# A change to a kernel

A Trainium2 kernel in raw Bass. Each change is traced through the code before it is run; then its result is given, and at the end why.

## The inputs

From the reference program:

~~~python
kernel_name = 'mk_perceiver_d2_seqx_r8_99e5c0'
~~~

The reference program's inputs, by name, type and shape:

~~~text
x: float32 [16, 64, 128]
ctx_1024: float32 [16, 1601, 128]
mask_Bx1x1xS2_ff0: float32 [16, 1, 1, 1601]
L0_xattn_Wq: float32 [128, 128]
L0_xattn_bq: float32 [128]
L0_xattn_Wk: float32 [128, 128]
L0_xattn_bk: float32 [128]
L0_xattn_Wv: float32 [128, 128]
L0_xattn_bv: float32 [128]
L0_attn_W_Q: float32 [128, 128]
L0_attn_W_K: float32 [128, 128]
L0_attn_W_V: float32 [128, 128]
L0_attn_W_o: float32 [128, 128]
L0_ffn_gate: float32 [128, 8]
L0_ffn_experts_w1: float32 [8, 128, 512]
L0_ffn_experts_w2: float32 [8, 512, 128]
L0_ffn_experts_w3: float32 [8, 128, 512]
L1_xattn_cq_w: float32 [128, 128]
L1_xattn_cq_b: float32 [128]
L1_xattn_ck_w: float32 [128, 128]
L1_xattn_ck_b: float32 [128]
L1_xattn_cv_w: float32 [128, 128]
L1_xattn_cv_b: float32 [128]
L1_xattn_co_w: float32 [128, 128]
L1_xattn_co_b: float32 [128]
L1_xattn_co_g: float32 [128]
L1_xattn_co_be: float32 [128]
L1_xattn_sq_w: float32 [128, 128]
L1_xattn_sq_b: float32 [128]
L1_xattn_sk_w: float32 [128, 128]
L1_xattn_sk_b: float32 [128]
L1_xattn_sv_w: float32 [128, 128]
L1_xattn_sv_b: float32 [128]
L1_xattn_so_w: float32 [128, 128]
L1_xattn_so_b: float32 [128]
L1_xattn_so_g: float32 [128]
L1_xattn_so_be: float32 [128]
L1_xattn_fi_w: float32 [128, 512]
L1_xattn_fi_b: float32 [512]
L1_xattn_fo_w: float32 [512, 128]
L1_xattn_fo_b: float32 [128]
L1_xattn_fo_g: float32 [128]
L1_xattn_fo_be: float32 [128]
L1_attn_key: float32 [256, 2, 128]
L1_attn_value: float32 [256, 2, 128]
L1_attn_in_w: float32 [384, 128]
L1_attn_in_b: float32 [384]
L1_attn_out_w: float32 [128, 128]
L1_attn_out_b: float32 [128]
L1_ffn_W_router: float32 [128, 8]
L1_ffn_b_router: float32 [8]
L1_ffn_W1: float32 [8, 128, 512]
L1_ffn_b1: float32 [8, 512]
L1_ffn_W2: float32 [8, 512, 128]
L1_ffn_b2: float32 [8, 128]
~~~

## The kernel

This version passes the check below. Parts that the changes do not touch are left out, as marked.

~~~python
from contextlib import ExitStack
import concourse.bass as bass
from concourse import mybir
F32 = mybir.dt.float32
F32R = mybir.dt.float32r
U32 = mybir.dt.uint32
ALU = mybir.AluOpType
ACT = mybir.ActivationFunctionType
AX = mybir.AxisListType.X
ABSMAX = bass.bass_isa.ReduceOp.max
BATCH, SEQ, DIM = 16, 64, 128
TOKENS = BATCH * SEQ
PAIRS = TOKENS // 128
HEADS, HD = 16, 8
KEYS = 1601
FULL = KEYS // 128
TAIL = KEYS - FULL * 128
KT = FULL + 1
KPAD = KEYS + 1
CHUNKS = [(0, 512), (512, 512), (1024, 512), (1536, KPAD - 1536)]
ROUNDS = PAIRS // 2
EXPERTS, FF = 8, 512
FC = FF // 128
EPS = 1e-5
QMAX = 127.0
ROUND = 12582912.0
NEG = -1e30
# ... lines 28 to 30 left out
    def __init__(self, sem, steps):
        self.sem, self.at, self.n = sem, {s: k + 1 for k, s in enumerate(steps)}, len(steps)
        assert len(self.at) == self.n
        self.steps, self.next = list(steps), 0
    def done(self, ins, step):
        assert self.steps[self.next] == step, (step, self.steps[self.next])
        self.next = (self.next + 1) % self.n
        ins.then_inc(self.sem, 1)
    def value(self, step, i=0):
        return i * self.n + self.at[step]
def build(nc, A, out, scratch, mask_parts):
    ctx = ExitStack()
    with ctx:
        def sb(name, shape, dt=F32):
            return ctx.enter_context(nc.sbuf_tensor(name, shape, dt))
        def sem(name):
            return ctx.enter_context(nc.semaphore(name))
        PS = ctx.enter_context(nc.psum_tensor("PS", [128, 8 * 512], F32))
        def bank(k, n=512, parts=128):
            return PS[0:parts, 512 * k:512 * k + n]
        consts = sb("consts", [128, C_END])
# ... lines 52 to 57 left out
        W = {}
# ... lines 59 to 69 left out
        COLS = {}
# ... lines 71 to 74 left out
        ROWS = {}
# ... lines 76 to 93 left out
        ctxT = sb("ctxT", [128, 2, KPAD])
# ... lines 95 to 105 left out
        KS = [sb("KS0", [128, 4, KPAD], F32R)[:, :, :],
              sb("KS1", [128, 4, KPAD], F32R)[:, :, :]]
        qh, ql = kh[:, 0:TOKENS], kl[:, 0:TOKENS]
        QS = sb("QS", [128, 4, TOKENS], F32R)
        QB = [sb(f"QB{b}", [128, 1024], F32R) for b in range(2)]
        VA = [value_area.rearrange("p (k h c) -> p k h c", k=KT, h=HEADS // 2),
              early[:, :].rearrange("p (k h c) -> p k h c", k=KT, h=HEADS // 2)]
        PT = sb("PT", [128, 2, 1024])
# ... lines 114 to 134 left out
        split_w = [[[QS[:, 2 * j + k, 512 * part:512 * part + 512] for part in range(2)] for k in range(2)] for j in range(2)]
        one = consts[:, C_ONE:C_ONE + 1]
        wcol = sb("wcol", [128, 2, PAIRS])
        top8 = sb("top8", [128, PAIRS, 8])
        topi = sb("topi", [128, PAIRS, 8], U32)
        gates = sb("gates", [128, 4, PAIRS, 2])
        den = sb("den", [128, PAIRS])
        hot = sb("hot", [128, PAIRS, EXPERTS])
        lg = sb("lg", [128, PAIRS, EXPERTS])
        nat_l1 = ctxT[:, :, :].rearrange("p b k -> p (b k)")
        Q_all, K_all = nat_l1[:, 0:TOKENS], nat_l1[:, TOKENS:2 * TOKENS]
        t_all = nat_l1[:, 2 * TOKENS:3 * TOKENS].rearrange("p (t d) -> p t d", t=PAIRS)
        hid = work_area[:, 0:FC * TOKENS].rearrange("p (c n) -> p c n", c=FC)
        V_all = expert_area[:, 0:2 * TOKENS]
        LANE = [dict(kbd=tail_area[:, 0:2048], pr=tail_area[:, 2048:3072], prT=prT[:, :],
                     values=tail_area[:, 3072:3360], bank=0),
                dict(kbd=PT[:, :, :].rearrange("p a n -> p (a n)"), pr=value_area[:, 0:1024],
                     prT=value_area[:, 1024:2048], values=value_area[:, 2048:2336], bank=4)]
        LANE[0].update(q=qT[:, :], smax=smax[:, :], ssum=ssum[:, :])
        LANE[1].update(q=o_sb[:, :], smax=sb("smax1", [128, HEADS])[:, :], ssum=sb("ssum1", [128, HEADS])[:, :])
        X = ctxT[:, :, :].rearrange("p b k -> p (b k)")[:, 0:3 * TOKENS].rearrange("p (s t) -> p s t", s=3)
        Y_all = PT[:, 0, :].rearrange("p (t d) -> p t d", t=PAIRS)
        WiT = early[:, 0:384].rearrange("p (c n) -> p c n", c=3)
        WoT = early[:, 384:512]
        amax = sb("amax", [128, 8])
        gmax = sb("gmax", [128, 8])
        qscale = sb("qscale", [128, 8])
        qinv = sb("qinv", [128, 8])
        unit = sb("unit", [128, 2])
        blank = sb("blank", [128, 1])
        blank_g = sb("blank_g", [128, 6])
        w_tT = prT[0:EXPERTS, :]
        P = {}
        def progress(name, steps):
            P[name] = Progress(sem(name), steps)
        def at(eng, name, step, i=0):
            eng.wait_ge(P[name].sem, P[name].value(step, i))
        loads = sem("weights_loaded")
        first_loads = sem("first_weights_loaded")
        mask_loaded = sem("mask_loaded")
# ... lines 175 to 178 left out
        def link(ins):
            ins.then_inc(dve_link, 1)
            state["links"] += 1
            nc.vector.wait_ge(dve_link, state["base"] + state["links"])
        def vdone(ins, name, step, i=0):
            P[name].done(ins, step)
            at(nc.vector, name, step, i)
        def in_loop(i, per_round, body):
            base, start = state["base"], state["links"]
            state["base"], state["links"] = base + start + i * per_round, 0
            body()
            assert state["links"] == per_round, (state["links"], per_round)
            state["base"], state["links"] = base, start
        def apart():
            nc.vector.memset(blank[:, :], 0.0)
        def apart_g(n, k):
            if not isinstance(n, int):
                nc.gpsimd.tensor_tensor(blank_g[:, k:k + 1], consts[:, 0:1], consts[:, 0:1], ALU.mult)
        V, T, S, G = nc.vector, nc.tensor, nc.scalar, nc.gpsimd
        def mm(o, l, r, start=True, stop=True, **k):
            return T.matmul(o, l, r, start=start, stop=stop, **k)
        def ln_all_vector(r, src, dst):
# ... lines 201 to 205 left out
            V.wait_ge(ln_stats, 2 * PAIRS * (r + 1))
            V.tensor_scalar(var_all[:, :].unsqueeze(2), mv_all[:, :, 1:2], EPS, None, ALU.add).then_inc(ln_var, 1)
            V.wait_ge(ln_rstd, r + 1)
            for t in range(PAIRS):
                V.tensor_scalar(dst[:, t, :], src[:, t, :], mv_all[:, t, 0:1], rstd_all[:, t:t + 1],
                                ALU.subtract, ALU.mult).then_inc(ln_xn, 1)
            V.wait_ge(ln_xn, PAIRS * (r + 1))
        def ln_all_gpsimd(r):
            G.wait_ge(ln_var, r + 1)
            G.tensor_tensor(rstd_all[:, :], var_all[:, :], minus_half.broadcast_to([128, PAIRS]), ALU.pow).then_inc(ln_rstd, 1)
        def transpose_vector(r):
            for h in range(2):
                V.wait_ge(ln_T, 2 * r + h + 1)
                V.tensor_copy(xT_all[:, 512 * h:512 * h + 512], bank(6 + h)).then_inc(ln_xT, 1)
        def transpose_tensor(r, src):
            for h in range(2):
                for t in range(4):
                    last = T.transpose(PS[:, 512 * (6 + h) + 128 * t:512 * (6 + h) + 128 * t + 128], src[:, 4 * h + t, :], ident)
                last.then_inc(ln_T, 1)
# ... lines 225 to 237 left out
        def transpose_heads():
            for h in range(2):
                for t in range(4):
                    last = T.transpose(PS[:, 512 * (6 + h) + 128 * t:512 * (6 + h) + 128 * t + 128], t_all[:, 4 * h + t, :], ident)
                last.then_inc(heads_T, 1)
        def heads_tensor(st, src, wv):
            for g in range(2 * PAIRS):
                for h in range(2):
                    last = mm(PS[64 * h:64 * h + 64, 2048 + 128 * g:2176 + 128 * g], src[:, 64 * g:64 * g + 64], wv)
            P[st + "_p"].done(last, "V")
            at(T, st + "_v", "V")
            T.wait_ge(sum_columns, 2 * int(st[1]) + 2)
            def scores(i, lane):
                L, n = LANE[lane], str(lane)
                at(T, st + "_k" + n, "kbd", i)
                at(T, st + "_g" + n, "kbd", i)
                for g in range(2):
                    for c in range(2):
                        last = mm(PS[SEQ * g:SEQ * g + SEQ, 512 * (L["bank"] + c):512 * (L["bank"] + c) + 512],
                                  L["q"][:, SEQ * g:SEQ * g + SEQ], L["kbd"][:, 1024 * g + 512 * c:1024 * g + 512 * c + 512])
                P[st + "_s" + n].done(last, "s")
            def two_tiles(i):
                for lane in range(2):
                    L, n = LANE[lane], str(lane)
                    at(T, st + "_a" + n, "exp", i)
                    for b in range(8):
                        last = T.transpose(PS[:, 512 * (L["bank"] + 2) + 128 * b:512 * (L["bank"] + 2) + 128 * b + 128],
                                           L["pr"][:, 128 * b:128 * b + 128], ident)
                    P[st + "_p" + n].done(last, "pT")
                    if not (isinstance(i, int) and i == ROUNDS - 1):
                        scores(i + 1, lane)
                    at(T, st + "_a" + n, "pT", i)
                    for g in range(2):
                        for b in range(8):
                            last = mm(PS[SEQ * g:SEQ * g + SEQ, 512 * (L["bank"] + 2) + 18 * b:512 * (L["bank"] + 2) + 18 * b + 18],
                                      L["prT"][:, 128 * b + SEQ * g:128 * b + SEQ * g + SEQ],
                                      L["values"][:, 144 * g + 18 * b:144 * g + 18 * b + 18])
                    P[st + "_o" + n].done(last, "o")
            for lane in range(2):
                scores(0, lane)
            two_tiles(0)
            with T.Fori(0, ROUNDS - 2) as i:
                two_tiles(i + 1)
            two_tiles(ROUNDS - 1)
        def heads_done(eng, st):
            if st == "a1":
                at(eng, st + "_v", "o")
            else:
                for lane in "01":
                    at(eng, st + "_v" + lane, "o", ROUNDS - 1)
        def attn_scalar(st, scale=1.0):
            with S.Fori(0, PAIRS // 2) as i:
                for lane in range(2):
                    at(S, st + f"_v{lane}", "sub", i)
                    P[st + f"_a{lane}"].done(S.activation(LANE[lane]["pr"], LANE[lane]["pr"], ACT.Exp, scale=scale), "exp")
                    P[st + f"_a{lane}"].done(
                        S.activation(LANE[lane]["values"].rearrange("p (b c) -> p b c", c=18)[:, :, 0:16],
                                     V_all[:, bass.ds(512 * i + 256 * lane, 256)].rearrange("p (b c) -> p b c", c=16),
                                     ACT.Copy), "values")
                    at(S, st + f"_p{lane}", "pT", i)
                    b = 512 * (LANE[lane]["bank"] + 2)
                    P[st + f"_a{lane}"].done(S.activation(LANE[lane]["prT"], PS[:, b:b + 1024], ACT.Copy), "pT")
        def spread_keys(eng, dst, tile, g):
            hm = head_mask.unsqueeze(2).broadcast_to([128, HEADS, SEQ])
            src = K_all[:, bass.ds(128 * tile + SEQ * g, SEQ)].unsqueeze(1).broadcast_to([128, HEADS, SEQ])
            return eng.tensor_tensor(dst[:, 1024 * g:1024 * g + 1024].rearrange("p (h k) -> p h k", h=HEADS), src, hm, ALU.mult)
        def attn_gpsimd(st):
            with G.Fori(0, PAIRS // 2) as i:
                for lane in range(2):
                    at(G, st + f"_k{lane}", "q", i)
                    apart_g(i, lane)
                    P[st + f"_g{lane}"].done(spread_keys(G, LANE[lane]["kbd"], 2 * i + lane, 1), "kbd")
        def attn_vector(st, q_bias, k_bias, v_bias, mask):
            for h in range(2):
                at(V, st + "_p", f"q{h}")
                dst = Q_all[:, 512 * h:512 * h + 512]
                if q_bias is None:
                    ins = V.tensor_scalar(dst, bank(h), HD ** -0.5, None, ALU.mult)
                else:
                    ins = V.tensor_scalar(dst, bank(h), q_bias, HD ** -0.5, ALU.add, ALU.mult)
                P[st + "_v"].done(ins, f"q{h}")
            for h in range(2):
                at(V, st + "_p", f"k{h}")
                dst = K_all[:, 512 * h:512 * h + 512]
                if k_bias is None:
                    ins = V.tensor_copy(dst, bank(2 + h))
                else:
                    ins = V.tensor_scalar(dst, bank(2 + h), k_bias, None, ALU.add)
                P[st + "_v"].done(ins, f"k{h}")
            heads_vector(st, mask)
            if v_bias is not None:
                for lane in "01":
                    at(V, st + "_v" + lane, "o", ROUNDS - 1)
                P[st + "_v"].done(V.tensor_tensor(t_all, t_all, v_bias, ALU.add), "o")
            for h in range(2):
                V.wait_ge(heads_T, 2 * int(st[1]) + h + 1)
                V.tensor_copy(K_all[:, 512 * h:512 * h + 512], bank(6 + h)).then_inc(heads_copied, 1)
            at(V, st + "_p", "y")
        def heads_vector(st, mask, unit=None):
            at(V, st + "_p", "V")
            for L in LANE:
                V.tensor_copy(L["values"].rearrange("p (b c) -> p b c", c=18)[:, :, 16:18],
                              consts[:, C_HEAD:C_HEAD + 2].unsqueeze(1).broadcast_to([128, 16, 2])).then_inc(sum_columns, 1)
            vdone(V.tensor_tensor(V_all.rearrange("p (g c) -> p g c", g=2 * PAIRS),
                                  PS[:, 2048:4096].rearrange("p (g c) -> p g c", g=2 * PAIRS),
                                  consts[:, C_VM2:C_VM2 + 128].unsqueeze(1).broadcast_to([128, 2 * PAIRS, 128]), ALU.mult),
                  st + "_v", "V")
            def keys(i, lane):
                L = LANE[lane]
                vdone(V.tensor_copy(L["q"], Q_all[:, bass.ds(256 * i + 128 * lane, 128)]), st + f"_k{lane}", "q", i)
                P[st + f"_k{lane}"].done(spread_keys(V, L["kbd"], 2 * i + lane, 0), "kbd")
            def subtract_max(i, lane):
                L = LANE[lane]
                at(V, st + f"_s{lane}", "s", i)
                sc = PS[:, 512 * L["bank"]:512 * L["bank"] + 1024].rearrange("p (h k) -> p h k", h=HEADS)
                p3 = L["pr"].rearrange("p (h k) -> p h k", h=HEADS)
                if mask is not None:
                    link(V.tensor_tensor(p3, sc, mask.unsqueeze(1).broadcast_to([128, HEADS, SEQ]), ALU.add))
                    sc = p3
                link(V.reduce_max(L["smax"], sc, AX))
                P[st + f"_v{lane}"].done(V.tensor_tensor(p3, sc, L["smax"].unsqueeze(2).broadcast_to([128, HEADS, SEQ]),
                                                         ALU.subtract), "sub")
            def normalise(i, lane):
                L = LANE[lane]
                at(V, st + f"_o{lane}", "o", i)
                blocks = PS[:, 512 * (L["bank"] + 2):512 * (L["bank"] + 2) + 144].rearrange("p (b c) -> p b c", c=18)
                s2 = L["ssum"].rearrange("p (b h) -> p b h", h=2)
                link(V.reciprocal(s2, blocks[:, :, 16:18]))
                if unit is not None:
                    link(V.tensor_scalar(L["ssum"], L["ssum"], unit, None, ALU.mult))
                P[st + f"_v{lane}"].done(
                    V.tensor_tensor(t_all[:, bass.ds(2 * i + lane, 1), :].rearrange("p t (b h d) -> p (t b) h d", b=8, h=2),
                                    blocks[:, :, 0:16].rearrange("p b (h d) -> p b h d", h=2),
                                    s2.unsqueeze(3).broadcast_to([128, 8, 2, HD]), ALU.mult), "o")
            def two_tiles(i):
                for lane in range(2):
                    subtract_max(i, lane)
                    if not (isinstance(i, int) and i == ROUNDS - 1):
                        keys(i + 1, lane)
                    if lane == 1:
                        normalise(i, 0)
                    elif not (isinstance(i, int) and i == 0):
                        normalise(i - 1, 1)
            for lane in range(2):
                keys(0, lane)
            two_tiles(0)
            with V.Fori(0, ROUNDS - 2) as i:
                in_loop(i, PER[st], lambda: two_tiles(i + 1))
            state["links"] += (ROUNDS - 2) * PER[st]
            two_tiles(ROUNDS - 1)
            normalise(ROUNDS - 1, 1)
        def route_tensor(st, r, gate, b2=None):
            for t in range(PAIRS):
                if t % 4 == 0:
                    T.wait_ge(ln_xT, 2 * r + t // 4 + 1)
                last = mm(PS[:, EXPERTS * t:EXPERTS * (t + 1)], xT_all[:, 128 * t:128 * t + 128], gate)
            P[st + "_p"].done(last, "log")
            if b2 is None:
                return
            at(T, st + "_v", "w")
            for t in range(PAIRS):
                last = T.transpose(PS[0:EXPERTS, 1024 + 128 * t:1152 + 128 * t], tok_w[:, t, :], ident)
            P[st + "_p"].done(last, "wT")
            at(T, st + "_v", "wT")
            for t in range(PAIRS):
                last = mm(PS[:, 2048 + 128 * t:2176 + 128 * t], w_tT[:, 128 * t:128 * t + 128], b2)
            P[st + "_p"].done(last, "b2")
        def route_scalar(st):
            at(S, st + "_v", "gap")
            P[st + "_a"].done(S.activation(gates[:, 2, :, :], gates[:, 1, :, :], ACT.Exp), "gate")
        def route_vector(st, bias=None):
            at(V, st + "_p", "log")
            logits = PS[:, 0:EXPERTS * PAIRS].rearrange("p (t e) -> p t e", t=PAIRS)
            if bias is None:
                link(V.tensor_copy(lg[:, :, :], logits))
            else:
                link(V.tensor_tensor(lg[:, :, :], logits, bias.unsqueeze(1).broadcast_to([128, PAIRS, EXPERTS]), ALU.add))
            found = 2 * PAIRS * int(st[1])
            for t in range(PAIRS):
# ... lines 417 to 421 left out
            link(V.tensor_copy(gates[:, 0, :, :], topi[:, :, 0:2]))
            vdone(V.tensor_tensor(gates[:, 1, :, :], top8[:, :, 0:2], top8[:, :, 0:1].broadcast_to([128, PAIRS, 2]), ALU.subtract),
                  st + "_v", "gap")
            at(V, st + "_a", "gate")
            link(V.reduce_sum(den[:, :], gates[:, 2, :, :], AX))
            link(V.reciprocal(den[:, :], den[:, :]))
            link(V.tensor_tensor(gates[:, 3, :, :], gates[:, 2, :, :], den[:, :].unsqueeze(2).broadcast_to([128, PAIRS, 2]), ALU.mult))
            every = [128, PAIRS, EXPERTS]
            for k, dst in enumerate((hot[:, :, :], tok_w[:, :, :])):
                link(V.tensor_tensor(dst, iota8.unsqueeze(1).broadcast_to(every), gates[:, 0, :, k:k + 1].broadcast_to(every), ALU.is_equal))
                link(V.tensor_tensor(dst, dst, gates[:, 3, :, k:k + 1].broadcast_to(every), ALU.mult))
            vdone(V.tensor_tensor(tok_w[:, :, :], tok_w[:, :, :], hot[:, :, :], ALU.add), st + "_v", "w")
        CH = range(FC)
        JT = [(j, t) for j in range(2) for t in range(2)]
        EXPERT_STEPS = []
# ... lines 437 to 439 left out
        def step_name(kind, n, c):
            return "%s%d%d" % (kind, *JT[n]) + ("" if c is None else str(c))
        def moe_progress(name, gated):
            progress(name + "_p", [step_name(*step) for step in EXPERT_STEPS])
            progress(name + "_a", [step_name(*step) for step in EXPERT_STEPS if step[0] == "h"])
            progress(name + "_v", ["w0", "w1"] + [step_name(*step) for step in EXPERT_STEPS if gated or step[0] == "y"])
            progress(name + "_x", ["hi", "lo"])
            progress(name + "_g", [f"{w}{part}{j}" for j in range(2) for w in (("w1", "w3") if gated else ("w1",))
                                   for part in ("hi", "lo")])
            P[name + "_w"] = [sem(name + f"_weights{j}") for j in range(2)]
        def moe_gpsimd(name, gated, i):
            for j in range(2):
                G.wait_ge(P[name + "_w"][j], 48 * i + 48)
                for k, w in enumerate((w1, w3) if gated else (w1,)):
                    hi, lo = split_w[j][k]
                    P[name + "_g"].done(G.tensor_tensor(hi, w[:, j, :], one.broadcast_to([128, FF]), ALU.mult), f"w{2 * k + 1}hi{j}")
                    at(G, name + "_g", f"w{2 * k + 1}hi{j}", i)
                    P[name + "_g"].done(G.tensor_tensor(lo, w[:, j, :], hi, ALU.subtract), f"w{2 * k + 1}lo{j}")
        def split_tokens(name, r):
            V.wait_ge(ln_xT, 2 * r + 2)
            vdone(V.tensor_copy(split_x[0], xT_all[:, :]), name + "_x", "hi")
            P[name + "_x"].done(V.tensor_tensor(split_x[1], xT_all[:, :], split_x[0], ALU.subtract), "lo")
        def moe_load(name, srcs, e, j):
            W1, W3, W2, B1 = srcs
            ld = P[name + "_w"][j]
            def dma(dst, src):
                nc.sync.dma_start(dst, src).then_inc(ld, 16)
            dma(w1[:, j, :], W1[bass.ds(e, 1), :, :].rearrange("e h f -> (e h) f"))
            dma(w2[:, j, :, :], W2[bass.ds(e, 1), :, :].rearrange("e (c p) n -> p (e c) n", p=128))
            if W3 is not None:
                dma(w3[:, j, :], W3[bass.ds(e, 1), :, :].rearrange("e h f -> (e h) f"))
            else:
                dma(b1[:, j, :], B1[bass.ds(e, 1), :].rearrange("e (c p) -> p (e c)", p=128))
        def moe_sync(sp, name, srcs):
            for j in range(2):
                moe_load(name, srcs, j, j)
            with sp.Fori(0, EXPERTS // 2 - 1) as i:
                for j in range(2):
                    at(sp, name + "_p", f"y{j}1", i)
                    moe_load(name, srcs, 2 * i + 2 + j, j)
# ... lines 480 to 509 left out
        def moe_scalar(name, gated, i):
            for kind, n, c in EXPERT_STEPS:
                if kind == "y":
                    continue
                at(S, name + "_p", step_name("h", n, c), i)
                if gated:
                    ins = S.activation(g_act[:, c % 2, :], bank(2 * (c % 2)), ACT.Silu)
                else:
                    j = JT[n][0]
                    ins = S.activation(hidT[n % 2][:, c, :], bank(2 * (c % 2)), ACT.Relu, bias=b1[:, j, c:c + 1])
                P[name + "_a"].done(ins, step_name("h", n, c))
        def moe_vector(name, gated, i):
            for j in range(2):
                vdone(V.tensor_copy(wcol[:, j, :].unsqueeze(2), tok_w[:, :, bass.ds(2 * i + j, 1)]), name + "_v", f"w{j}", i)
# ... lines 524 to 528 left out
                        P[name + "_v"].done(V.tensor_tensor(hidT[n % 2][:, c, :], g_act[:, c % 2, :],
                                                            bank(2 * (c % 2) + 1), ALU.mult), step_name("h", n, c))
# ... lines 531 to 540 left out
        QUANT = ["wi", "wo", "X", "Q", "O", "Y"]
        TG = [(0, 4), (4, 4), (8, 4), (12, 1)]
        progress("pre_p", ["WqT", "WvT"])
        progress("pre_v", ["WqT", "WvT"])
        CT = [(b, g) for b in range(2) for g in range(4)]
# ... lines 546 to 553 left out
        for st in ("a0", "a1", "a2"):
# ... lines 555 to 564 left out
        for st in ("r0", "r1"):
# ... lines 566 to 575 left out
        CS = range(len(CHUNKS))
        MAXIMA = [(p, c) for p in range(8) for c in CS]
# ... lines 578 to 599 left out
        mask_stacked = sem("mask_stacked")
        ctxT_loaded = [sem(f"ctxT_loaded{q}") for q in range(2)]
        qs_stacked = sem("qs_stacked")
        ks_stacked = [sem(f"ks_stacked{g}") for g in range(4)]
        nm_stacked = sem("nm_stacked")
        mask_split = sem("mask_split")
        mask_padded = sem("mask_padded")
        mask_saved = sem("mask_saved")
        moe_progress("e0", True)
        moe_progress("e1", False)
        progress("qw_v", ["wi", "wo", "quantised", "wiT"])
        progress("qw_p", ["wiT", "woT"])
        progress("qx_p", [f"X{s}{h}" for s in range(3) for h in range(2)])
        progress("qx_v", ["X", "Q", "O", "Y", "x"])
        progress("q_all", ["wi", "wo", "X", "Q", "O", "Y"])
        progress("qo_v", ["Xint", "Oint"])
        progress("qo_p", ["y"])
        stored = sem("stored")
        x_updated = sem("x_updated")
        consts_ready = sem("consts_ready")
        stacks_ready = sem("stacks_ready")
        ctx.enter_context(nc.allow_non_contiguous_dma(reason="bias columns"))
        block = ctx.enter_context(nc.Block())
        ctx_in = A["ctx_1024"]
        x_view = A["x"].rearrange("b s d -> (b s) d").rearrange("(t p) d -> p t d", p=128)
        out_view = out.rearrange("b s d -> (b s) d").rearrange("(t p) d -> p t d", p=128)
        WLOADS = []
        for name, t in W.items():
            src = A[name]
            if name == "L1_xattn_fo_w":
                src = src.rearrange("(c p) n -> p c n", p=128)
# ... lines 631 to 638 left out
        FIRST = [w for w in WLOADS if w[0] in (W["L0_xattn_Wq"], W["L0_xattn_Wk"], W["L0_xattn_Wv"],
                                               COLS["L0_xattn_bq"], COLS["L0_xattn_bk"], ROWS["L0_xattn_bv"])]
        WLOADS = [w for w in WLOADS if w not in FIRST]
        N_W = len(WLOADS) + 16
        def pairs(eng, pair):
            with eng.Fori(0, 3) as i:
                pair(2 * i, 0)
                pair(2 * i + 1, 1)
            pair(6, 0)
            pair(7, 1)
        def slots(eng, slot):
            for n in (-2, -1, 0, 1):
                slot(n, n % 2)
            with eng.Fori(0, 5) as i:
                slot(2 * i + 2, 0)
                slot(2 * i + 3, 1)
            for n in (12, 13, 14, 15, 16):
                slot(n, n % 2)
        BESIDE = {k: ([], None) for k in range(KT)}
# ... lines 658 to 662 left out
        def present(item, n):
            c = isinstance(n, int)
            if item == "sum":
                return not (c and n < 1)
            if item[0] == "k":
                return not (c and n > 13)
            return not (c and (n < -1 or n > 14))
        def maxima(n, k, part=None):
            m = [item for item in BESIDE[k][0] if present(item, n)]
            return m if part is None else (m[:2], m[2:])[part]
        def side(n, k):
            item = BESIDE[k][1]
            return [item] if item and present(item, n) else []
# ... lines 676 to 695 left out
        def load_pair(n, q):
            for b in range(2):
                row = ctx_in[bass.ds(2 * n + b, 1), :, :].rearrange("b k d -> (b k) d")
                nc.sync.dma_start(ctx_nat[q][:, b, 0:FULL, :], row[0:FULL * 128, :].rearrange("(p t) d -> p t d", t=FULL)
                                  ).then_inc(ctx_loaded[q], 16)
                nc.sync.dma_start(ctx_nat[q][0:TAIL, b, FULL, :], row[FULL * 128:KEYS, :]).then_inc(ctx_loaded[q], 16)
        def load_context(n, q):
            nc.sync.dma_start(ctxT[:, q, 0:KEYS], scratch[bass.ds(n, 1), :, :].rearrange("b p k -> (b p) k")
                              ).then_inc(ctxT_loaded[q], 16)
        def sync_slot(n, q):
            c = isinstance(n, int)
            if not (c and n > 14):
# ... lines 708 to 712 left out
                nc.sync.dma_start(stack[98:100, :, :].bitcast(F32),
                                  mask_parts[:, bass.ds(n + 1, 1), :].broadcast_to([2, 4, KPAD])).then_inc(mask_stacked, 16)
                for g in range(4):
                    for k, src in enumerate((kh, kh, kl)):
# ... lines 717 to 726 left out
        def _(sp):
            sp.dma_start(x[:, :, :], x_view).then_inc(x_loaded, 16)
            sp.dma_start(consts[:, :], A["consts"]).then_inc(consts_loaded, 16)
            for t, src in FIRST:
                sp.dma_start(t[:, :], src).then_inc(first_loads, 16)
# ... lines 732 to 747 left out
            def save(n):
                for b in range(2):
                    at(sp, "ct_a", f"ct{b}3", n)
                    sp.dma_start(scratch[bass.ds(2 * n + b, 1), :, :].rearrange("b p k -> (b p) k"), ctxT[:, b, 0:KEYS]
                                 ).then_inc(ctxT_saved[b], 16)
            def save_and_load(n, q):
                save(n + 1)
                at(sp, "ca_p", "pc", n)
                load_pair(n + 2, q)
# ... lines 757 to 770 left out
            sp.wait_ge(stacks_ready, 3)
            for g in range(4):
                for k, src in enumerate((qh, ql, qh)):
                    sp.dma_start(QS[32 * k:32 * k + 32, g, :].bitcast(F32), src[32 * g:32 * g + 32, :].bitcast(F32)
                                 ).then_inc(qs_stacked, 16)
            for n in (-1, 0, 1):
                sync_slot(n, n % 2)
            with sp.Fori(0, 5) as i:
                sync_slot(2 * i + 2, 0)
                sync_slot(2 * i + 3, 1)
            for n in (12, 13, 14, 15):
                sync_slot(n, n % 2)
            sp.wait_ge(P["e0_v"].sem, 4 * P["e0_v"].n)
            heads_done(sp, "a2")
            moe_sync(sp, "e1", (A["L1_ffn_W1"], None, A["L1_ffn_W2"], A["L1_ffn_b1"]))
            sp.wait_ge(P["e1_v"].sem, 4 * P["e1_v"].n)
            sp.dma_start(out_view, x[:, :, :]).then_inc(stored, 16)
            sp.wait_ge(stored, 16)
            for b in range(2):
                sp.wait_ge(ctxT_saved[b], 16 * PAIRS)
        @block.gpsimd
        def _(g):
            G.memset(co_w[:, :, :], 0.0)
            G.memset(cv_b[:, :], 0.0).then_inc(consts_ready, 1)
            g.wait_ge(consts_loaded, 16)
            ln_all_gpsimd(0)
            g.wait_ge(mask_loaded, 16)
            G.memset(mask_sb[:, KEYS:KPAD], NEG).then_inc(mask_padded, 1)
            g.wait_ge(mask_padded, 1)
            tiles = "b (t p) -> b t p"
            perm_in = mask_sb[:, 0:FULL * 128].rearrange("b (p t) -> b t p", t=FULL)
            G.tensor_copy(mask_hi[:, 0:FULL * 128].rearrange(tiles, t=FULL), perm_in).then_inc(mask_padded, 1)
            G.tensor_copy(mask_hi[:, FULL * 128:KPAD], mask_sb[:, FULL * 128:KPAD]).then_inc(mask_split, 1)
# ... lines 804 to 809 left out
            def all_max(k, step, stage):
                at(G, stage, step)
                P["q_all"].done(G.partition_all_reduce(gmax[:, k:k + 1], amax[:, k:k + 1], 128, ABSMAX),
                                QUANT[k])
            all_max(0, "wi", "qw_v")
# ... lines 815 to 817 left out
            ln_all_gpsimd(2)
            with g.Fori(0, EXPERTS // 2) as i:
                moe_gpsimd("e0", True, i)
            g.wait_ge(P["e0_v"].sem, 4 * P["e0_v"].n)
            G.memset(VA[0], 1.0).then_inc(consts_ready, 1)
# ... lines 823 to 825 left out
            def slot(n, q):
                c = isinstance(n, int)
                if not (c and (n < -1 or n > 14)):
# ... lines 829 to 831 left out
                    P["qb_g"].done(G.tensor_tensor(QB[1 - q][:, :].rearrange("p (g h q) -> p g h q", g=4, h=4),
                                   QS[:, :, bass.ds(SEQ * (n + 1), SEQ)].unsqueeze(2).broadcast_to([128, 4, 4, SEQ]),
                                   consts[:, C_QM:C_QM + 4].unsqueeze(1).unsqueeze(3).broadcast_to([128, 4, 4, SEQ]),
                                   ALU.mult), "qb")
# ... lines 836 to 865 left out
        def _(act):
            act.wait_ge(first_loads, 16 * len(FIRST))
            act.wait_ge(consts_loaded, 16)
            def copy_context(b, g, n):
                if g == 0 and not (isinstance(n, int) and n < 1):
                    act.wait_ge(ctxT_saved[b], 16 * n)
                    at(S, "ca_p", "s", n - 1)
                at(S, "ct_p", f"ct{b}{g}", n)
                w = 512 if g < 3 else TAIL
                P["ct_a"].done(S.activation(ctxT[:, b, 512 * g:512 * g + w], bank(4 + g % 2, w), ACT.Copy), f"ct{b}{g}")
            def pair(n, q):
                for m, (b, g) in enumerate(CT):
                    if m == 3:
                        at(S, "ca_v", "max", n)
                        P["ca_a"].done(S.activation(P0, PS[:, 0:KEYS], ACT.Exp, bias=l0s[:, 3:4],
                                                    scale=float(DIM) ** -0.5, accum_out=l0s[:, 4:5]), "exp")
                    if not (isinstance(n, int) and n > 6):
                        copy_context(b, g, n + 1)
# ... lines 884 to 892 left out
            with act.Fori(0, EXPERTS // 2) as i:
                moe_scalar("e0", True, i)
            act.wait_ge(P["e0_v"].sem, EXPERTS // 2 * P["e0_v"].n)
            S.activation(QS[:, :, :].rearrange("p g t -> p (g t)"), consts[:, C_QROW:C_QROW + 1].broadcast_to([128, 4 * TOKENS]),
                         ACT.Copy).then_inc(stacks_ready, 1)
# ... lines 898 to 949 left out
        def _(pe):
# ... lines 951 to 981 left out
            def probabilities(g, n):
                if g == 0:
                    at(T, "ca_a", "exp", n)
                if g >= 2:
                    at(T, "ca_v", f"p{g - 2}", n)
                k0, k = TG[g]
                rows = 128 if g < 3 else TAIL
                for j in range(k):
                    o = 512 * (6 + g % 2) + 128 * j
                    last = T.transpose(PS[0:rows, o:o + 128], P0[:, (k0 + j) * 128:(k0 + j) * 128 + rows], ident)
                P["ca_p"].done(last, f"p{g}")
# ... lines 993 to 1137 left out
                for c in range(FC):
                    last = mm(PS[:, 2048 + 128 * t:2048 + 128 * t + 128], hid[:, c, 128 * t:128 * t + 128],
                              W["L1_xattn_fo_w"][:, c, :], start=c == 0, stop=c == FC - 1)
            P["ff_p"].done(last, "fy")
            at(T, "qw_v", "quantised")
            for c in range(3):
                last = T.transpose(bank(c, 128), W["L1_attn_in_w"][:, c, :], ident)
            P["qw_p"].done(last, "wiT")
            P["qw_p"].done(T.transpose(bank(3, 128), W["L1_attn_out_w"][:, :], ident), "woT")
            pe.wait_ge(ln_xn, 8 * PAIRS)
            transpose_tensor(6, u_all)
            pe.wait_ge(ln_xT, 14)
            for s_ in range(3):
                for h in range(2):
                    P["qx_p"].done(mm(bank(2 * s_ + h), WiT[:, s_, :], xT_all[:, 512 * h:512 * h + 512]), f"X{s_}{h}")
            at(T, "qo_v", "Xint")
            heads_tensor("a2", X[:, 2, :], ident)
            at(T, "qo_v", "Oint")
            transpose_heads()
            pe.wait_ge(heads_copied, 6)
            for t in range(PAIRS):
                last = mm(PS[:, 128 * t:128 * t + 128], K_all[:, 128 * t:128 * t + 128], WoT)
            P["qo_p"].done(last, "y")
            pe.wait_ge(ln_xn, 9 * PAIRS)
            transpose_tensor(7, u_all)
            route_tensor("r1", 7, W["L1_ffn_W_router"][:, :], W["L1_ffn_b2"][:, :])
            at(T, "r1_v", "end")
            at(T, "e1_x", "lo")
            with pe.Fori(0, EXPERTS // 2) as i:
                moe_tensor("e1", False, i)
        @block.vector
        def _(dve):
# ... lines 1170 to 1177 left out
            def rows_of(name):
                return ROWS[name][:, :].unsqueeze(1).broadcast_to([128, PAIRS, 128])
            x_now = x[:, :, :]
            ln_all_vector(0, x, u_all)
# ... lines 1182 to 1190 left out
            def copy_queries(n, q):
                P["qk_v"].done(V.tensor_copy(l0qk[:, q, :], l0qk_all[:, bass.ds(128 * n, 128)]), "qk")
            def pair(n, q, meanwhile=None):
                at(V, "ca_p", "s", n)
                link(V.reduce_max(l0s[:, 1:2], PS[:, 0:KEYS], AX))
                qb = qb_all[:, bass.ds(n, 1)]
                link(V.tensor_tensor(l0s[:, 2:3], l0s[:, 1:2], qb, ALU.add))
# ... lines 1198 to 1214 left out
            def quant_scale(k):
                at(V, "q_all", QUANT[k])
                link(V.tensor_scalar(qscale[:, k:k + 1], gmax[:, k:k + 1], 1.0 / QMAX, 1e-8, ALU.mult, ALU.max))
                link(V.reciprocal(qinv[:, k:k + 1], qscale[:, k:k + 1]))
            def quantise(t, k):
                link(V.tensor_scalar(t, t, qinv[:, k:k + 1], ROUND, ALU.mult, ALU.add))
                link(V.tensor_scalar(t, t, ROUND, QMAX, ALU.subtract, ALU.min))
                return V.tensor_scalar(t, t, -QMAX - 1.0, None, ALU.max)
            def largest(k, src):
                return V.reduce_max(amax[:, k:k + 1], src, AX, apply_absolute_value=True)
            def weights_largest():
                dve.wait_ge(loads, 16 * N_W)
                vdone(largest(0, wi), "qw_v", "wi")
                vdone(largest(1, wo), "qw_v", "wo")
            def weights_quantised():
                quant_scale(0)
                link(quantise(wi, 0))
                quant_scale(1)
                vdone(quantise(wo, 1), "qw_v", "quantised")
# ... lines 1234 to 1237 left out
                def two_pairs():
                    pair(2 * i, 0)
                    pair(2 * i + 1, 1)
# ... lines 1241 to 1260 left out
            def add_bias(b):
                link(V.tensor_tensor(u_all[:, :, :], u_all[:, :, :], rows_of(b), ALU.add))
            def post_norm(y, g, be, r):
                link(V.tensor_tensor(t_all, y, u_all[:, :, :], ALU.add))
                ln_all_vector(r, t_all, t_all)
                link(V.tensor_tensor(t_all, t_all, rows_of(g), ALU.mult))
                return V.tensor_tensor(u_all[:, :, :], t_all, rows_of(be), ALU.add)
            def beside(item, n, q):
# ... lines 1269 to 1286 left out
                elif item[0] == "m":
                    p, c = int(item[1]), int(item[2])
                    at(V, "max_p", item, n + 1)
                    P["max_v"].done(V.reduce_max(mx[:, p, c:c + 1], bank((4 * p + c) % 2, CHUNKS[c][1]), AX), item)
            def slot(n, q):
                for k in range(KT):
                    passed = side(n, k - 1) if k else []
                    for item in passed + maxima(n, k) if k == 2 else maxima(n, k, 0) + passed + maxima(n, k, 1):
                        beside(item, n, q)
            ln_all_vector(3, x, u_all)
            transpose_vector(3)
            for h in range(2):
                at(V, "q3_p", f"q{h}")
                vdone(V.tensor_scalar(PT[:, 0, 512 * h:512 * h + 512], bank(h), COLS["L1_xattn_cq_b"][:, 0:1], HD ** -0.5,
                                      ALU.add, ALU.mult), "q3_v", f"qf{h}")
            dve.wait_ge(mask_saved, 32)
            vdone(V.tensor_copy(qh, PT[:, 0, :]), "q3_v", "qh")
# ... lines 1304 to 1318 left out
            link(post_norm(y8, "L1_xattn_fo_g", "L1_xattn_fo_be", 6))
            V.tensor_tensor(x_now, x_now, u_all[:, :, :], ALU.add).then_inc(x_updated, 1)
            dve.wait_ge(x_updated, 1)
            at(V, "qw_p", "woT")
            for c in range(3):
                link(V.tensor_copy(WiT[:, c, :], bank(c, 128)))
            vdone(V.tensor_copy(WoT, bank(3, 128)), "qw_v", "wiT")
            ln_all_vector(7, x, u_all)
            transpose_vector(6)
            for s_ in range(3):
                for h in range(2):
                    at(V, "qx_p", f"X{s_}{h}")
                    link(V.tensor_scalar(X[:, s_, :].rearrange("p (s l) -> p l s", l=BATCH)[:, 8 * h:8 * h + 8, :],
                                         bank(2 * s_ + h).rearrange("p (l s) -> p l s", s=SEQ), qscale[:, 0:1],
                                         COLS["L1_attn_in_b"][:, s_:s_ + 1], ALU.mult, ALU.add))
            Xf = X[:, :, :].rearrange("p s t -> p (s t)")
            vdone(largest(2, Xf), "qx_v", "X")
            quant_scale(2)
            link(quantise(Xf, 2))
            link(V.tensor_scalar(X[:, 0, :], X[:, 0, :], qscale[:, 2:3], HD ** -0.5, ALU.mult, ALU.mult))
            vdone(largest(3, X[:, 0, :]), "qx_v", "Q")
            quant_scale(3)
            link(quantise(X[:, 0, :], 3))
            vdone(V.tensor_tensor(unit[:, 0:1], qscale[:, 2:3], qscale[:, 3:4], ALU.mult), "qo_v", "Xint")
            heads_vector("a2", block_mask, qscale[:, 2:3])
            for lane in "01":
                at(V, "a2_v" + lane, "o", ROUNDS - 1)
            Of = t_all.rearrange("p t d -> p (t d)")
            vdone(largest(4, Of), "qx_v", "O")
            quant_scale(4)
            vdone(quantise(Of, 4), "qo_v", "Oint")
            link(V.tensor_tensor(unit[:, 1:2], qscale[:, 1:2], qscale[:, 4:5], ALU.mult))
            for h in range(2):
                dve.wait_ge(heads_T, 4 + h + 1)
                V.tensor_copy(K_all.rearrange("p (l s) -> p s l", l=BATCH)[:, 32 * h:32 * h + 32, :],
                              bank(6 + h).rearrange("p (s l) -> p s l", l=BATCH)).then_inc(heads_copied, 1)
            at(V, "qo_p", "y")
            link(V.scalar_tensor_tensor(Y_all, PS[:, 0:1024].rearrange("p (t d) -> p t d", t=PAIRS), unit[:, 1:2],
                                        rows_of("L1_attn_out_b"), ALU.mult, ALU.add))
            Yf = Y_all.rearrange("p t d -> p (t d)")
            vdone(largest(5, Yf), "qx_v", "Y")
            quant_scale(5)
            link(quantise(Yf, 5))
            xf = x[:, :, :].rearrange("p t d -> p (t d)")
            vdone(V.scalar_tensor_tensor(xf, Yf, qscale[:, 5:6], xf, ALU.mult, ALU.add), "qx_v", "x")
            ln_all_vector(8, x, u_all)
            transpose_vector(7)
            split_tokens("e1", 7)
            route_vector("r1", router_b[:, :])
            at(V, "r1_p", "wT")
            vdone(V.tensor_copy(w_tT, PS[0:EXPERTS, 1024:2048]), "r1_v", "wT")
            at(V, "r1_p", "b2")
            vdone(V.tensor_tensor(x_now, x_now, PS[:, 2048:3072].rearrange("p (t d) -> p t d", t=PAIRS), ALU.add), "r1_v", "end")
            with dve.Fori(0, EXPERTS // 2) as i:
                in_loop(i, PER["e1"], lambda: moe_vector("e1", False, i))
SCHEDULE = ((1, "sum", 0), (2, "v0", 3), (3, "v1", 4), (4, "v2", 4), (5, "v3", 4), (6, "k0", 4),
            (7, "k1", 4), (8, "k2", 4), (9, "k3", 5), (10, "nm", 0))
PER = {"ca": 8, "a0": 6, "e0": 12, "a1": 4, "a2": 8, "e1": 12}
def constants():
# ... lines 1378 to 1382 left out
    ch = np.arange(128)[None] // HD
    c[:, C_VM2:C_VM2 + 128] = ch % 2 == p[:, None] // 64
    c[:, C_CAUSAL:C_CAUSAL + 64] = np.where(np.arange(64)[None] <= p[:, None] % 64, 0.0, NEG)
    c[:, C_BLK:C_BLK + 64] = np.where(np.arange(64)[None] // BATCH == (p[:, None] % 64) // BATCH, 0.0, NEG)
# ... lines 1387 to 1396 left out
NAMES = [
# ... lines 1398 to 1406 left out
def kernel(**inputs):
# ... lines 1408 to 1413 left out
    aps = {name: nc.dram_tensor("in_" + name, a.shape, F32, kind="ExternalInput").ap() for name, a in arrays.items()}
    out = nc.dram_tensor("out_0", (BATCH, SEQ, DIM), F32, kind="ExternalOutput").ap()
    scratch = nc.dram_tensor("context_transposed", (BATCH, 128, KEYS), F32, kind="Internal").ap()
    mask_parts = nc.dram_tensor("mask_parts", (2, BATCH, KPAD), F32, kind="Internal").ap()
# ... lines 1418 to 1421 left out
~~~

## The check

Each version is built for the chip and then run in the instruction-level simulator with its race detector on. The run must end, and the outputs must be finite and agree with the reference within bounds. A version can fail by a data race, a semaphore race, a deadlock, NaN or inf, wrong values, a read of memory that it has not written, or a refusal by the build. The simulator fills memory that was never written with NaN and refuses most reads of bytes that still belong to an earlier tile.

## Change 1, to the kernel above

~~~diff
--- before.py
+++ after.py
@@ -156,6 +156,7 @@
         Y_all = PT[:, 0, :].rearrange("p (t d) -> p t d", t=PAIRS)
         WiT = early[:, 0:384].rearrange("p (c n) -> p c n", c=3)
         WoT = early[:, 384:512]
+        xmax = sb("xmax", [128, 3])
         amax = sb("amax", [128, 8])
         gmax = sb("gmax", [128, 8])
         qscale = sb("qscale", [128, 8])
@@ -334,14 +335,9 @@
                 V.tensor_copy(K_all[:, 512 * h:512 * h + 512], bank(6 + h)).then_inc(heads_copied, 1)
             at(V, st + "_p", "y")
         def heads_vector(st, mask, unit=None):
-            at(V, st + "_p", "V")
             for L in LANE:
                 V.tensor_copy(L["values"].rearrange("p (b c) -> p b c", c=18)[:, :, 16:18],
                               consts[:, C_HEAD:C_HEAD + 2].unsqueeze(1).broadcast_to([128, 16, 2])).then_inc(sum_columns, 1)
-            vdone(V.tensor_tensor(V_all.rearrange("p (g c) -> p g c", g=2 * PAIRS),
-                                  PS[:, 2048:4096].rearrange("p (g c) -> p g c", g=2 * PAIRS),
-                                  consts[:, C_VM2:C_VM2 + 128].unsqueeze(1).broadcast_to([128, 2 * PAIRS, 128]), ALU.mult),
-                  st + "_v", "V")
             def keys(i, lane):
                 L = LANE[lane]
                 vdone(V.tensor_copy(L["q"], Q_all[:, bass.ds(256 * i + 128 * lane, 128)]), st + f"_k{lane}", "q", i)
@@ -380,6 +376,11 @@
                         normalise(i - 1, 1)
             for lane in range(2):
                 keys(0, lane)
+            at(V, st + "_p", "V")
+            vdone(V.tensor_tensor(V_all.rearrange("p (g c) -> p g c", g=2 * PAIRS),
+                                  PS[:, 2048:4096].rearrange("p (g c) -> p g c", g=2 * PAIRS),
+                                  consts[:, C_VM2:C_VM2 + 128].unsqueeze(1).broadcast_to([128, 2 * PAIRS, 128]), ALU.mult),
+                  st + "_v", "V")
             two_tiles(0)
             with V.Fori(0, ROUNDS - 2) as i:
                 in_loop(i, PER[st], lambda: two_tiles(i + 1))
@@ -612,7 +613,7 @@
         progress("qx_p", [f"X{s}{h}" for s in range(3) for h in range(2)])
         progress("qx_v", ["X", "Q", "O", "Y", "x"])
         progress("q_all", ["wi", "wo", "X", "Q", "O", "Y"])
-        progress("qo_v", ["Xint", "Oint"])
+        progress("qo_v", ["V", "Oint"])
         progress("qo_p", ["y"])
         stored = sem("stored")
         x_updated = sem("x_updated")
@@ -783,9 +784,10 @@
             sp.wait_ge(P["e0_v"].sem, 4 * P["e0_v"].n)
             heads_done(sp, "a2")
             moe_sync(sp, "e1", (A["L1_ffn_W1"], None, A["L1_ffn_W2"], A["L1_ffn_b1"]))
-            sp.wait_ge(P["e1_v"].sem, 4 * P["e1_v"].n)
-            sp.dma_start(out_view, x[:, :, :]).then_inc(stored, 16)
-            sp.wait_ge(stored, 16)
+            for t in range(2):
+                at(sp, "e1_v", f"y1{t}", EXPERTS // 2 - 1)
+                sp.dma_start(out_view[:, 4 * t:4 * t + 4, :], x[:, 4 * t:4 * t + 4, :]).then_inc(stored, 16)
+            sp.wait_ge(stored, 32)
             for b in range(2):
                 sp.wait_ge(ctxT_saved[b], 16 * PAIRS)
         @block.gpsimd
@@ -1150,7 +1152,7 @@
             for s_ in range(3):
                 for h in range(2):
                     P["qx_p"].done(mm(bank(2 * s_ + h), WiT[:, s_, :], xT_all[:, 512 * h:512 * h + 512]), f"X{s_}{h}")
-            at(T, "qo_v", "Xint")
+            at(T, "qo_v", "V")
             heads_tensor("a2", X[:, 2, :], ident)
             at(T, "qo_v", "Oint")
             transpose_heads()
@@ -1331,15 +1333,17 @@
                     link(V.tensor_scalar(X[:, s_, :].rearrange("p (s l) -> p l s", l=BATCH)[:, 8 * h:8 * h + 8, :],
                                          bank(2 * s_ + h).rearrange("p (l s) -> p l s", s=SEQ), qscale[:, 0:1],
                                          COLS["L1_attn_in_b"][:, s_:s_ + 1], ALU.mult, ALU.add))
-            Xf = X[:, :, :].rearrange("p s t -> p (s t)")
-            vdone(largest(2, Xf), "qx_v", "X")
+                link(V.reduce_max(xmax[:, s_:s_ + 1], X[:, s_, :], AX, apply_absolute_value=True))
+            vdone(V.reduce_max(amax[:, 2:3], xmax[:, :], AX), "qx_v", "X")
             quant_scale(2)
-            link(quantise(Xf, 2))
+            vdone(quantise(X[:, 2, :], 2), "qo_v", "V")
+            link(quantise(X[:, 0, :], 2))
             link(V.tensor_scalar(X[:, 0, :], X[:, 0, :], qscale[:, 2:3], HD ** -0.5, ALU.mult, ALU.mult))
             vdone(largest(3, X[:, 0, :]), "qx_v", "Q")
+            link(quantise(X[:, 1, :], 2))
             quant_scale(3)
             link(quantise(X[:, 0, :], 3))
-            vdone(V.tensor_tensor(unit[:, 0:1], qscale[:, 2:3], qscale[:, 3:4], ALU.mult), "qo_v", "Xint")
+            link(V.tensor_tensor(unit[:, 0:1], qscale[:, 2:3], qscale[:, 3:4], ALU.mult))
             heads_vector("a2", block_mask, qscale[:, 2:3])
             for lane in "01":
                 at(V, "a2_v" + lane, "o", ROUNDS - 1)
~~~

### Trace

1. The diff, hunk by hunk.
 - Allocation: a new tensor `xmax`, [128, 3] fp32, 12 bytes per partition.
 - `heads_vector`, used by a0, a1 and a2: `at(V, st + "_p", "V")` and the masked copy PSUM 2048:4096 -> `V_all` move from the top to after `keys(0, lane)`. The `sum_columns` copies and the first keys now run before that wait.
 - `qo_v` steps: "Xint" becomes "V".
 - Sync tail: one store becomes two, each after `y1{t}` of trip 3; `stored` is awaited at 32.
 - Tensor: the wait before `heads_tensor("a2", ...)` becomes `qo_v` "V".
 - Vector, a2 preamble: X's maximum is taken per section through `xmax`; X is quantised in the order 2, 0, 1; `unit[:, 0:1]` is linked rather than signalling `qo_v`.

2. `xmax`: is each byte written before it is read? The loop over `s_` = 0, 1, 2 ends each trip with `link(V.reduce_max(xmax[:, s_:s_ + 1], X[:, s_, :], AX, apply_absolute_value=True))`, at the indentation of the `s_` loop, so both halves of the section are present. Each of those halves is itself linked, so its write has completed before the reduction. After trip 2 all three columns are written and awaited. `V.reduce_max(amax[:, 2:3], xmax[:, :], AX)` needs no absolute value because its inputs are non-negative. The operands are fp32 in SBUF, [128, 1024] -> [128, 1] and [128, 3] -> [128, 1], along the free axis, which VectorE can reduce. The space total cannot be formed; 12 bytes is small growth.

3. Quantisation order. X[:, 2], X[:, 0] and X[:, 1] each use `qinv[:, 2:3]`, written by `quant_scale(2)` under links. Inside `quantise` the first two operations are linked and the third is returned; section 2's goes to `vdone`, the others to `link`, so every chained read on VectorE has a wait. Section 0 is then scaled, reduced to `amax[:, 3:4]`, and "Q" is signalled. Section 1 is quantised while GpSimd reduces column 3 into `gmax`, which shares no bytes with X or `qinv`. `quant_scale(3)` then waits for `q_all` "Q" before reading `gmax[:, 3:4]`. Is section 1 finished before keys use it? Its last operation is linked, and `keys` comes later on VectorE; GpSimd reads `K_all` only after `a2_k` "q". Values are the same as before, element for element.

4. `qo_v`: "V" is 1 and "Oint" is 2. `vdone(quantise(X[:, 2, :], 2), "qo_v", "V")` comes first, `vdone(quantise(Of, 4), "qo_v", "Oint")` second, so the assertion in `done` holds. Printed waits name only "V" and "Oint". Parts of the Scalar and GpSimd blocks are left out, so a leftover "Xint" there cannot be read.

5. TensorE now starts the a2 V matmuls earlier. Could it overwrite PSUM that VectorE still reads? The matmuls write columns 2048:4096, banks 4 to 7. Banks 4 and 5 held X section 2, read by the linked `tensor_scalar` operations for `s_` = 2, all complete before `qo_v` reaches 1. Banks 6 and 7 were read by `transpose_vector(6)`, and TensorE holds `pe.wait_ge(ln_xT, 14)`. Between `qo_v` = 1 and the moved `at(V, "a2_p", "V")`, VectorE touches only SBUF: X[:, 0], X[:, 1], scales, `values`, `q`, `kbd`. TensorE reads X[:, 2, :], which is `t_all`, the third 1024 columns of `nat_l1`; VectorE writes columns 0:2048 meanwhile. `normalise` writes `t_all` only after the "o" matmuls, later in TensorE's order. Disjoint.

6. The moved wait. What else did it protect? It proved that the V matmuls and everything earlier on TensorE had completed. In a0 and a1 VectorE has already waited for `k1`, and in a2 for `X21`; matmuls complete in program order, so earlier TensorE reads of the LANE areas are covered by those. Only the V matmuls themselves are newly concurrent. Their a2 operands are X[:, 2] and `ident`, neither written by `sum_columns` copies or keys. For a0 and a1 the call is inside `attn_tensor`, left out, as are the definitions of `xT_all` and the areas; an alias of those operands with `qT`, `o_sb`, `tail_area`, `PT` or `value_area` cannot be checked, and no printed line shows one.

7. Does the new order cycle? VectorE: two `sum_columns` increments, keys(0, 0), keys(0, 1), then the wait for "V" from TensorE. `keys` waits only on its own "q". TensorE's V matmuls need none of these keys; it then waits for `a2_v` "V", `sum_columns` >= 2, 4 or 6 by layer, `k` and `g` "kbd". GpSimd's trip 0 needs `q` alone. VectorE's two_tiles(0) waits for "s", which follows its own "V". No cycle. `V_all` is written before any "sub", and ScalarE's `values` copy waits for "sub" in trip 0, the middle trips and trip 3 alike.

8. Counters. `keys` and the masked copy use `vdone`, not `link`, so PER["a2"] = 8 is unaffected: per lane and trip, one masked add, one max, one reciprocal and one unit multiply, 4 x 2 = 8. The extra links in the preamble occur outside loops and only raise `state["links"]` consistently.

9. `unit[:, 0:1]` lost its semaphore. If it is the a2 Exp scale (the call is left out), `attn_scalar` waits for "sub" before Exp; VectorE issued that subtraction after waiting for the linked write, so the order holds transitively.

10. The split store. Ungated `e1_v` has w0, w1 and the four y steps, n = 6. If the y steps are in JT order, `y10` in trip 3 is 18 + 5 = 23 and `y11` is 24, the old 4 * n. `moe_vector` is partly left out, but PER["e1"] = 12 over four (j, t) gives three links plus one `done` each, matching four token tiles per half. At 23 tiles 0 to 3 would then be final, since three additions were awaited and the fourth carries the increment. VectorE's later writes are to tiles 4 to 7, disjoint from the first DMA. All `e1_v` increments come from one strict FIFO engine, so 23 is not met by another increment. The destinations `out_view[:, 4t:4t+4]` are disjoint too.

11. Is sharing `stored` between two DMAs a race? The Trainium skill's DMA page warns of intermediate values on a shared semaphore; here the only wait is 32, the full sum of both, so it cannot pass early.

12. Weighing: no fault follows from the printed lines. The riskiest new access is the early V matmul into banks 4 and 5, closed by `vdone(quantise(X[:, 2, :], 2), "qo_v", "V")` after the linked PSUM reads. The residue is unseen aliases in a0 and a1 and the unseen mapping of y steps to token tiles. The forecast is that the version passes.

Verdict before the run: it passes the check (chance of passing: 85 in 100).

### Result

The version failed with a data race.

~~~text
RaceCondition: Single-core race (core 0)
READ(ctxT) without proper synchronization with prior op WRITE(ctxT) which is DVE instruction #170, but this READ is only synchronized with DVE instructions through #169.
Prior Instruction I-6752 : DVE TensorScalarPtr wait:S[a0_p]>=1 out=[dt.float32@ctxT_set:[[3204, 128], [1, 512]]] in=[dt.float32@PS_set:[[4096, 128], [1, 512]], 0.3535533905932738] op0=AluOpType.mult reverse0=False op1=AluOpType.bypass reverse1=False apply_transpose=False is_tensor_scalar_addr=False is_scalar_tensor_tensor=False is_tensor_tensor_scan=False negate_second_output=False  update:S[a0_v]++1
Current Instruction I-6761 : DVE TensorCopy out=[dt.float32@qT_set:[[128, 128], [1, 128]]] in=[dt.float32@ctxT_set:[[3204, 128], [1, 128]]]  update:S[a0_k0]++1
~~~

## Trying a fix

The current instruction I-6761 is the `L["q"]` copy of `keys(0, 0)` in a0: it reads `Q_all`, which lies in `ctxT`, and increments `a0_k0`. The prior I-6752, DVE #170, writes a 512-column half of `Q_all` at `a0_p` >= 1, so it is `q0`. The message's reader is synchronized only through #169. In `attn_vector` the four Q and K writes signal `a0_v` through `done`, without a VectorE wait. Formerly the masked copy's `vdone` waited for the later `a0_v` "V" before any keys; the change moved that `vdone` behind both `keys` calls. The repair must supply completion of q0, q1, k0 and k1 before `heads_vector`. One wait for "k1" does so for a0 and a1, including `spread_keys` on VectorE and, through `q`, on GpSimd. The a2 preamble links its writes already.

~~~diff
--- before.py
+++ after.py
@@ -326,4 +326,5 @@
                     ins = V.tensor_scalar(dst, bank(2 + h), k_bias, None, ALU.add)
                 P[st + "_v"].done(ins, f"k{h}")
+            at(V, st + "_v", "k1")
             heads_vector(st, mask)
             if v_bias is not None:
~~~

The wait counts every Q and K increment, so the first keys read finished bytes while the V matmuls may still run. It adds no increment or link and depends only on VectorE instructions already issued, so neither `PER` nor any later count moves and no cycle arises. The risk left is a fault hidden behind the first: an unseen alias between the V matmul's operands and the LANE areas, or the unseen token mapping behind the split store. Chance of passing: 82 in 100.

The patched version passed the check.

The run confirms that the wait cures the reported race and that no further fault stops this check; the patched version was not run on a chip. The early V matmuls and the rest of the change stay. What it gives up is small: in a0 and a1 the two `sum_columns` copies now also stand behind the wait. Ending the `k1` write with `vdone` would do the same. The text before the run asked for slightly too much: `keys(0, 0)` and `keys(0, 1)`, with GpSimd's trip 0, read only columns 0 to 255 of `Q_all` and `K_all`, which `q0` and `k0` write. The bytes of `q1` and `k1` are first read by the keys of round 2, behind the masked copy's `vdone`, so a wait for "k0" before the first keys would be enough.

## Why change 1 failed

The message fixes the rule: same-engine program order does not synchronise the read. `done` only increments; unlike `vdone`, it adds no wait on VectorE. Before the change, the `vdone` of the masked copy, ahead of the first keys, supplied the missing wait for the bare increments.

On a chip it is unclear. The Trainium skill's VectorE page says a same-engine read-after-write is not made safe by the drain, yet measured one intervening VectorE operation removing the staleness. Here `q1`, `k0`, `k1` and two `sum_columns` copies intervene.

The trace in hindsight. Step 6 went wrong. It asked what else the moved wait protected, but looked only at `at(V, st + "_p", "V")`, the wait on TensorE. The block also carried the wait inside `vdone(..., st + "_v", "V")`, on VectorE's own counter. "Only the V matmuls themselves are newly concurrent" is therefore false. Having waited on TensorE for `k1` says nothing about VectorE's own writes for `q0` to `k1`.

The printed `def vdone`, against the bare `P[st + "_v"].done(ins, f"q{h}")`, followed by `V.tensor_copy(L["q"], Q_all[...])`, showed it. Step 3 made this very check for a2, where links close it, but not for `attn_vector`. Step 7 said `keys` waits only on its own "q" and did not ask who wrote `Q_all`. Step 12's statement that no fault follows from the printed lines falls with it.

To carry over. When an instruction that waits for its own completion is moved later, list every earlier instruction of its engine which its wait covered, and check each access of the bytes those instructions touch, read or write, that now comes before it, on the same engine too.
